# A change to a kernel

A Trainium2 kernel in raw Bass. Each change is traced through the code before it is run; then its result is given, and at the end why.

## The inputs

From the reference program:

~~~python
kernel_name = 'mk_lm_tower_d1_tok_ids768_r4_3c4454'
~~~

The reference program's inputs, by name, type and shape:

~~~text
x: int32 [2, 2048]
L0_tok_color_W: float32 [4, 64]
L0_tok_shape_W: float32 [4, 64]
L0_tok_quantity_W: float32 [4, 64]
L0_tok_special_W: float32 [6, 192]
L0_attn_norm1_w: float32 [192]
L0_attn_in_proj_w: float32 [192, 920]
L0_attn_conv_w: float32 [512, 4]
L0_attn_conv_b: float32 [512]
L0_attn_dt_bias: float32 [24]
L0_attn_A_log: float32 [24]
L0_attn_D: float32 [24]
L0_attn_out_proj_w: float32 [384, 192]
L0_attn_norm2_w: float32 [192]
L0_attn_w_gate: float32 [192, 768]
L0_attn_w_up: float32 [192, 768]
L0_attn_w_down: float32 [768, 192]
L0_ffn_gate_weight: float32 [8, 192]
L0_ffn_gate_bias: float32 [8]
L0_ffn_w1: float32 [8, 128, 192]
L0_ffn_w2: float32 [8, 192, 128]
L0_ffn_w3: float32 [8, 128, 192]
L0_ffn_sw1: float32 [128, 192]
L0_ffn_sw2: float32 [192, 128]
L0_ffn_sw3: float32 [128, 192]
~~~

## The kernel

This version passes the check below. Parts that the changes do not touch are left out, as marked.

~~~python
from contextlib import ExitStack
import concourse.bass as bass
from concourse import mybir
ALU = mybir.AluOpType
ACT = mybir.ActivationFunctionType
AX_X = mybir.AxisListType.X
F32 = mybir.dt.float32
F16 = mybir.dt.float16
BF16 = mybir.dt.bfloat16
I32 = mybir.dt.int32
NB = 2
L = 2048
Q = 128
NC = L // Q
D = 192
DH, DT = 128, D - 128
V = 70
DI = 384
NH, HD = 24, 16
NS = 64
KC = 4
NM = (DI + 2 * NS) // 128
DM = 768
# ... lines 24 to 30 stand in the diff
ZD = DI + NH
COL_X = ZD
COL_G = COL_X + NM * 128
COL_U = COL_G + DM
COL_E = COL_U + DM
# ... lines 36 to 47 stand in the diff
FAR = -12000.0
EMB_SCALE = float(D) ** 0.5
PRE_V, FRONT_V, BACK_V = 3, 11, 23
PRE_P, DECAY_P = 1, 7
def later(c):
    return not (isinstance(c, int) and c == 0)
class Steps:
    def __init__(self, per):
        self.per, self.n = per, 0
    def start(self):
        self.n = 0
    def next(self, c):
        self.n += 1
        return c * self.per + self.n
    def reached(self, c):
        return c * self.per + self.n
def program(nc, tokens, position, vocab_ids, table, weights, norms, conv_w, conv_b, shared_rows, d_skip, w_out, w_down,
            w2, identity, lower_ones, head_rows, pair_rows, spread_rows, out):
    with ExitStack() as ctx:
        def sb(name, shape, dt=F32):
            return ctx.enter_context(nc.sbuf_tensor(name, shape, dt))
        def sem(name):
            return ctx.enter_context(nc.semaphore(name))
# ... lines 71 to 85 left out
        at = 2 * NH + NE
# ... lines 87 to 90 left out
        dsk = sb("dsk", [128, KT])
        spread16 = sb("spread16", [128, KT, 2, 128], F16)
        wo = sb("wo", [128, DI // 128, D])
        wd = sb("wd", [128, NF, D])
        w2t = sb("w2t", [128, NE + 1, D])
        idf = sb("idf", [128, 128])
# ... lines 97 to 102 stand in the diff
        mrows, prows = pairs_of[:, 0], pairs_of[:, 1]
        mhalf = sb("mhalf", [128, 2])
# ... lines 105 to 119 left out
        xs = sb("xs", [128, NM, NB, Q])
# ... lines 121 to 125 left out
        dl = sb("dl", [128, NB, NH])
        dt_ = sb("dt_", [128, NB, NH])
        ap_ = sb("ap_", [128, NB, NH])
        ag_ = sb("ag_", [128, NB, NH])
        ac_ = sb("ac_", [128, NB, NH])
        am_ = sb("am_", [128, NB, NH])
# ... lines 132 to 152 stand in the diff
        ss = sb("ss", [128, NB])
        vv = sb("vv", [128, NB])
        rm = sb("rm", [128, NB])
        vn = sb("vn", [128, NB, D])
        v_h = sb("v_h", [128, 2, NB * Q], F16)
        v_l = sb("v_l", [128, NB * Q], F16)
# ... lines 159 to 186 left out
        NHH = 4
        hh = w_raw[:, 0:NHH * NB * Q].rearrange("p (s t) -> p s t", s=NHH)
        NWT = 3
        at = NHH * NB * Q
# ... lines 191 to 194 left out
        sums = nc.dram_tensor("sums", (NB, 2, 64, Q), F16, kind="Internal").ap()
        bank = [ctx.enter_context(nc.psum_tensor(f"bank{i}", [128, 512], F32)) for i in range(8)]
        p_pair = bank[0:2]
        p_out = bank[2:4]
        p_misc, p_d0, p_d1, p_y = bank[4:8]
        p_d = (p_d0, p_d1)
        in_first, in_small, in_w, in_late = sem("in_first"), sem("in_small"), sem("in_w"), sem("in_late")
        setup_v, setup_a, setup_p = sem("setup_v"), sem("setup_a"), sem("setup_p")
# ... lines 203 to 220 left out
        cum_done, eend_ready = sem("cum_done"), sem("eend_ready")
        cumx_done = [sem(f"cumx_done{i}") for i in range(2)]
        ecx_ready = [sem(f"ecx_ready{i}") for i in range(2)]
        g_done, gm_ready, bt_ready = sem("g_done"), sem("gm_ready"), sem("bt_ready")
        xt_done = [sem(f"xt_done{b}") for b in range(NB)]
        lj_high, lj_ready = sem("lj_high"), sem("lj_ready")
        xd_ready = [sem(f"xd_ready{b}") for b in range(NB)]
        xk_ready = sem("xk_ready")
        ri_in, sums_out = sem("ri_in"), sem("sums_out")
        NR = NB * NQ
        d_done = sem("d_done")
        e_ready = sem("e_ready")
# ... lines 233 to 238 stand in the diff
        sn_done = [sem(f"sn_done{b}") for b in range(NB)]
        s_decayed = [sem(f"s_decayed{b}") for b in range(NB)]
        s_ready = [sem(f"s_ready{b}") for b in range(NB)]
        y_sum = [sem(f"y_sum{b}") for b in range(NB)]
# ... lines 243 to 262 left out
        def settle(eng):
            eng.sem_inc(passed, 1)
# ... lines 265 to 274 left out
        def _(sp):
            def load_weights():
# ... lines 277 to 279 left out
                sp.dma_start(wt_raw[DT:128, part], weights[DH:D, part]).then_inc(in_w, 16)
                sp.dma_start(nrm[:], norms).then_inc(in_w, 16)
            def load_small():
# ... lines 283 to 286 left out
                for dst, src in small:
                    sp.dma_start(dst, src).then_inc(in_small, 16)
            def load(c):
                if later(c):
                    sp.wait_ge(onehot_ready, c)
                settle(sp)
                sp.dma_start(tok[:], tokens[:, bass.ds(c * Q, Q)].partition_broadcast(V)).then_inc(tokens_in, 16)
                if later(c):
                    sp.wait_ge(h0_ready, c)
                settle(sp)
                sp.dma_start(pos[:], position[bass.ds(c * Q, Q), :]).then_inc(position_in, 16)
            def sums_in_rows(c):
                if not later(c):
                    sp.wait_ge(setup_v, SETUP_V)
                sp.wait_ge(lj_ready, c + 1)
                settle(sp)
                sp.dma_start(sums.rearrange("b f r i -> r b f i"), lj[0:64]).then_inc(sums_out, 16)
                sp.wait_ge(sums_out, c * 16 + 16)
                settle(sp)
                if later(c):
                    sp.wait_ge(d_done, c * NR)
# ... lines 308 to 315 stand in the diff
                sp.dma_start(out[:, bass.ds(c * Q, Q), :].rearrange("b t d -> t b d"), acc[:]).then_inc(out_written, 16)
            def body(p, f, b):
# ... lines 318 to 325 left out
            sp.dma_start(ids[:], vocab_ids).then_inc(in_first, 16)
            sp.dma_start(tab[:], table).then_inc(in_first, 16)
            load(0)
            sp.dma_start(idf[:], identity).then_inc(in_first, 16)
# ... lines 330 to 332 left out
            sp.dma_start(w_raw[:, rest], weights[0:DH, rest]).then_inc(in_late, 16)
            sp.dma_start(wt_raw[0:DT, rest], weights[DH:D, rest]).then_inc(in_late, 16)
            sp.dma_start(wt_raw[DT:128, rest], weights[DH:D, rest]).then_inc(in_late, 16)
            sp.dma_start(wo[:], w_out).then_inc(in_late, 16)
            sp.dma_start(wd[:], w_down).then_inc(in_late, 16)
            sp.dma_start(w2t[:], w2).then_inc(in_late, 16)
            run(sp, body)
            sp.wait_ge(out_written, 16 * NC)
        @block.gpsimd
        def _(pool):
            pool.memset(mhalf[:], -0.5).then_inc(setup_p, 1)
            pool.memset(state[:], 0.0).then_inc(setup_p, 1)
            pool.memset(xr[:, :, :, 0:KC - 1], 0.0).then_inc(setup_p, 1)
            pool.memset(ones16[:], 1.0).then_inc(setup_p, 1)
            pool.memset(xd[:], 0.0).then_inc(setup_p, 1)
# ... lines 348 to 351 left out
            def rsqrt(c, ready, src, scale, bias, mid, dst, chain, steps, k, done):
                pool.wait_ge(ready, c + 1)
                settle(pool)
                pool.tensor_scalar(mid, src, scale, bias, ALU.mult, ALU.add).then_inc(chain, 1)
                pool.wait_ge(chain, c * steps + k)
                pool.tensor_tensor(dst, mid, mhalf[:], ALU.pow).then_inc(done, 1)
            def pre(c):
                rsqrt(c, stat_ready, mv[:, :, 1], 1.0 + 1e-6, 1e-11, var0[:], r0[:], pre_p, PRE_P, 1, r0_ready)
            def keep(c):
# ... lines 361 to 363 left out
                settle(pool)
                pool.tensor_copy(h0[:], h0_next[:]).then_inc(h0_copied, 1)
            def halo(c):
# ... lines 367 to 389 stand in the diff
            def gate(c, b):
                pool.wait_ge(y_sum[b], c + 1)
                pool.wait_ge(zs_ready[0], c + 1)
                pool.wait_ge(zs_ready[1], c + 1)
                pool.tensor_tensor(y[:, b], y[:, b], zs[:, :, b, :], ALU.mult).then_inc(y_ready[b], 1)
            def mixed(c):
                pool.wait_ge(back_a, c * 2 + 2)
                settle(pool)
                pool.tensor_scalar(vv[:], ss[:], 1.0 / D, 1e-6, ALU.mult, ALU.add).then_inc(back_p, 1)
                pool.wait_ge(back_p, c + 1)
                pool.tensor_tensor(rm[:], vv[:], mhalf[:], ALU.pow).then_inc(rm_ready, 1)
# ... lines 401 to 403 left out
            def steps_decay(c):
                decay_steps.start()
                pool.wait_ge(dl_ready, c + 1)
                if later(c):
                    pool.wait_ge(xd_ready[1], c)
                    pool.wait_ge(cum_done, c)
                pool.wait_ge(am_ready, c + 1)
                pool.tensor_tensor(dt_[:], am_[:], dl[:], ALU.add).then_inc(decay_p, 1)
                pool.wait_ge(decay_p, decay_steps.next(c))
                pool.tensor_tensor(ap_[:], dt_[:], aexp[:].unsqueeze(1).to_broadcast([128, NB, NH]), ALU.mult).then_inc(decay_p, 1)
                pool.wait_ge(decay_p, decay_steps.next(c))
                settle(pool)
                pool.tensor_scalar(ag_[:], ap_[:], DEAD, ROUND, ALU.min, ALU.add).then_inc(decay_p, 1)
# ... lines 417 to 420 left out
                pool.tensor_scalar(pa[:, :, 0:2, 0:HF], halves(ag_), ROUND, None, ALU.subtract).then_inc(decay_p, 1)
                pool.wait_ge(decay_p, decay_steps.next(c))
                pool.tensor_tensor(halves(ar_), halves(ac_), pa[:, :, 0:2, 0:HF], ALU.subtract).then_inc(decay_p, 1)
                pool.wait_ge(decay_p, decay_steps.next(c))
                settle(pool)
                pool.tensor_copy(pa[:, :, 0:2, 16:16 + HF], halves(ar_)).then_inc(decay_p, 1)
# ... lines 427 to 430 left out
            def experts(c, p):
                for e in range(NP):
                    pool.wait_ge(weighed, c * NP + e + 1)
                    if e == 0:
# ... lines 435 to 438 left out
                        pool.tensor_tensor(acc[:], wt_out[:, 0], h1[:], ALU.add).then_inc(acc_done, 1)
                    else:
                        pool.wait_ge(acc_done, c * NP + e)
                        pool.tensor_tensor(acc[:], acc[:], wt_out[:, e % NWT], ALU.add).then_inc(acc_done, 1)
                    if p is not None:
                        if e == 3:
                            halo(p)
            def norm2(b):
# ... lines 447 to 452 stand in the diff
                if f is not None:
                    decayed(f, 0)
                    keep(f)
                    gate(f, 0)
# ... lines 457 to 462 stand in the diff
                if f is not None:
                    decayed(f, 1)
# ... lines 465 to 474 left out
        def _(act):
# ... lines 476 to 554 left out
            def operands(c):
                act.wait_ge(cum_done, c + 1)
                if later(c):
                    act.wait_ge(d_done, c * NR)
                    act.wait_ge(sums_out, c * 16)
                for f in range(2):
                    ins = act.copy(lj[0:32, :, f, :], p_misc[32 * f:32 * (f + 1), 0:NB * Q].rearrange("p (b i) -> p b i", b=NB))
                ins.then_inc(lj_high, 1)
            def decays(c):
                act.wait_ge(lj_ready, c + 1)
# ... lines 565 to 571 stand in the diff
                    if later(c):
                        act.wait_ge(t1_ready[1], c)
                    act.activation(ecx[:, t], p_d[i][:, 0:(t.stop - t.start) * NB * Q]
                                   .rearrange("p (k b t) -> p k b t", b=NB, t=Q), ACT.Exp, scale=-1.0)\
                        .then_inc(ecx_ready[i], 1)
            def scan(c, b, between):
                for q in range(NQ):
                    if q in between:
                        between[q]()
                    r = b * NQ + q
                    act.wait_ge(d_done, c * NR + r + 1)
                    if later(c) or r - NER + 1 > 0:
                        act.wait_ge(m_ready, c * NR + r - NER + 1)
                    act.activation(er[:, r % NER], p_d[r % 2][:].rearrange("p (h i) -> p h i", h=HG), ACT.Exp)\
                        .then_inc(e_ready, 1)
            def mixed(c):
                act.wait_ge(m_out, c + 1)
                if later(c):
                    act.wait_ge(rm_ready, c)
                for b in range(NB):
                    if later(c):
                        act.wait_ge(back_a, c * 2)
                    act.activation(junk[:, b, :], p_out[0][:, b * D:(b + 1) * D], ACT.Square, accum_out=ss[:, b:b + 1])\
                        .then_inc(back_a, 1)
            def mixed_norm(c):
                act.wait_ge(rm_ready, c + 1)
                if later(c):
                    act.wait_ge(vt_done, c)
                for b in range(NB):
                    ins = act.activation(vn[:, b, :], p_out[0][:, b * D:(b + 1) * D], ACT.Copy, scale=rm[:, b:b + 1])
                ins.then_inc(vn_ready, 1)
# ... lines 603 to 664 left out
                split(b, vt_done, p_out[1], v_h, (gu_done, NF), v_hi_ready, v_hi_tail)
            def split_x(b):
# ... lines 667 to 673 stand in the diff
                if b is not None:
                    split_v(b)
# ... lines 676 to 705 left out
        def _(ve):
            pre_steps, front_steps, back_steps = Steps(PRE_V), Steps(FRONT_V), Steps(BACK_V)
            setup_steps = Steps(0)
            def setup_table():
                ve.wait_ge(in_first, 48)
                ve.tensor_scalar(tab_rest[:, 0, :], tab[:], EMB_SCALE, None, ALU.mult).then_inc(setup_v, 1)
                ve.wait_ge(setup_v, setup_steps.next(0))
                ve.tensor_copy(tab3[:, 0, :], tab_rest[:, 0, :]).then_inc(setup_v, 1)
                ve.wait_ge(setup_v, setup_steps.next(0))
                ve.tensor_tensor(tab_rest[:, 1, :], tab_rest[:, 0, :], tab3[:, 0, :], ALU.subtract).then_inc(setup_v, 1)
                ve.wait_ge(setup_v, setup_steps.next(0))
                ve.tensor_copy(tab3[:, 1, :], tab_rest[:, 1, :]).then_inc(setup_v, 1)
                ve.wait_ge(setup_v, setup_steps.next(0))
                ve.tensor_tensor(tab3[:, 2, :], tab_rest[:, 1, :], tab3[:, 1, :], ALU.subtract).then_inc(setup_v, 1)
                ve.wait_ge(setup_v, setup_steps.next(0))
            def setup_first():
                ve.wait_ge(in_small, 16 * N_SMALL)
                ve.wait_ge(setup_p, SETUP_P)
                ve.tensor_copy(spread16[0:64].rearrange('r k f c -> r k (f c)'), spread).then_inc(setup_v, 1)
# ... lines 725 to 737 stand in the diff
                ve.scalar_tensor_tensor(w_lo[:, 0:COL_G], w_raw[:, 0:COL_G], nrm[:, 0:1], w_hi[:, 0:COL_G],
                                        ALU.mult, ALU.subtract).then_inc(w_in_lo, 1)
                ve.scalar_tensor_tensor(wt_lo[:, 0:COL_G], wt_raw[:, 0:COL_G], nrm[:, 1:2], wt_hi[:, 0:COL_G],
# ... lines 741 to 748 stand in the diff
                ve.wait_ge(w_rest_hi, part + 1)
                m, x = slice(COL_G, COL_E), slice(COL_E, COLS)
                if part == 0:
                    ve.scalar_tensor_tensor(w_lo[:, m], w_raw[:, m], nrm[:, 2:3], w_hi[:, m],
                                            ALU.mult, ALU.subtract).then_inc(w_rest_lo, 1)
                elif part == 1:
                    ve.scalar_tensor_tensor(wt_lo[:, m], wt_raw[:, m], nrm[:, 3:4], wt_hi[:, m],
                                            ALU.mult, ALU.subtract).then_inc(w_rest_lo, 1)
# ... lines 757 to 800 left out
            def convolve_tap(c, m, k):
# ... lines 802 to 807 left out
                last = m == NM - 1 and k == KC - 1
                ve.scalar_tensor_tensor(xa[:, m], xr[:, m, :, k:k + Q], cw_[:, m, k:k + 1], xa[:, m], ALU.mult, ALU.add)\
                    .then_inc(xa_ready if last else front_v, 1)
# ... lines 811 to 814 left out
            def steps_dt(c):
                ve.wait_ge(dt_done, c + 1)
                if later(c):
                    ve.wait_ge(pab_ready, c)
                ve.tensor_tensor(dx[:], p_out[0][:, DT_AT:DT_AT + NB * NH].rearrange("p (b h) -> p b h", b=NB),
                                 dtb.unsqueeze(1).to_broadcast([128, NB, NH]), ALU.add).then_inc(dx_ready, 1)
                ve.wait_ge(dx_ready, c + 1)
                ve.scalar_tensor_tensor(dn[:], dx[:], -1.0, dx[:], ALU.mult, ALU.min).then_inc(dn_ready, 1)
# ... lines 823 to 830 stand in the diff
                    ve.wait_ge(d_done, c * NR)
                    ve.wait_ge(sums_out, c * 16)
                for f in range(2):
                    ins = ve.tensor_tensor(lj[32:64, :, f, :], p_misc[32 * f:32 * (f + 1), 0:NB * Q]
                                           .rearrange("p (b i) -> p b i", b=NB), lj[0:32, :, f, :], ALU.subtract)
                ins.then_inc(lj_ready, 1)
            def scaled_x(c, b):
                ve.wait_ge(xt_done[b], c + 1)
                ve.wait_ge(pab_ready, c + 1)
                if later(c):
                    ve.wait_ge(xw_ready[b], c)
                    ve.wait_ge(yq_done, c * NR)
                blocks = xd[:, b].rearrange("p (g o) (s d) -> p g (o s) d", o=2, s=2)[:, :, 0:4:3, :]
                ve.tensor_tensor(blocks, p_d[b][:, 0:DI].rearrange("p (g o d) -> p g o d", o=2, d=HD),
                                 dt_[:, b, :].rearrange("p (g o) -> p g o", o=2).unsqueeze(3)
                                 .to_broadcast([128, NH // 2, 2, HD]), ALU.mult).then_inc(xd_ready[b], 1)
            def scan(c, b, between):
                for q in range(NQ):
                    r = b * NQ + q
                    ve.wait_ge(e_ready, c * NR + r + 1)
                    if q == 0:
                        ve.wait_ge(gm_ready, c + 1)
# ... lines 853 to 870 stand in the diff
                if later(c):
                    ve.wait_ge(m_out, c)
                ve.tensor_tensor(y[:, b], p_y[:, 0:DI].rearrange("p (k i) -> p k i", k=KT), t1[:, b], ALU.add)\
                    .then_inc(y_sum[b], 1)
            def new_state(c, b):
                ve.wait_ge(sn_done[b], c + 1)
                ve.wait_ge(s_decayed[b], c + 1)
                ve.tensor_tensor(state[NS:128, b, :], state[NS:128, b, :], p_misc[NS:128, 0:DI], ALU.add).then_inc(s_ready[b], 1)
            def mixed(c):
                ve.wait_ge(vn_ready, c + 1)
                ve.wait_ge(h0_copied, c + 1)
                if later(c):
                    ve.wait_ge(h1_ready, c)
                ve.tensor_tensor(hm[:], p_out[0][:, 0:NB * D].rearrange("p (b d) -> p b d", b=NB), h0[:], ALU.add)\
                    .then_inc(hm_ready, 1)
# ... lines 886 to 918 left out
            def norm2(c):
                second_input(c)
                norm2_stats(c)
            def norm2_apply(c):
                ve.wait_ge(r2_ready, c + 1)
                if later(c):
                    ve.wait_ge(xnt_done, c)
                for b in range(NB):
                    ins = ve.tensor_scalar(xn[:, b, :], h1[:, b, :], mv2[:, b, 0:1], r2[:, b:b + 1], ALU.subtract, ALU.mult)
                ins.then_inc(xn_ready, 1)
# ... lines 929 to 1033 left out
            def body(p, f, b):
                def mixed_and_tokens():
                    if p is not None:
# ... lines 1037 to 1043 stand in the diff
                    split_v(b)
                else:
                    pre_onehot(p)
# ... lines 1047 to 1051 left out
                else:
                    pre_norm(p)
                    pre_apply(p)
                    if not later(p):
# ... lines 1056 to 1063 stand in the diff
                    norm2_apply(b)
                if b is not None:
# ... lines 1066 to 1099 left out
        def _(pe):
            def split_products(out_, cols, hi, lo, toks, weights_first):
                parts = ((w_hi[:, cols], hi[:, 0, toks]), (wt_hi[:, cols], hi[:, 1, toks]), (w_hi[:, cols], lo[:, toks]),
# ... lines 1103 to 1145 left out
            def project_in_x(c):
                pe.wait_ge(u_hi_ready, c + 1)
                pe.wait_ge(u_hi_tail, c + 1)
                pe.wait_ge(u_lo_ready, c + 1)
                pe.wait_ge(u_lo_tail, c + 1)
                if later(c):
                    pe.wait_ge(e_ready, c * NR)
                settle(pe)
                for i in range(2):
                    for j in range(2):
                        col = COL_X + (2 * i + j) * 128
                        ins = split_products(p_d[i][:, j * NB * Q:(j + 1) * NB * Q], slice(col, col + 128),
                                             u_h, u_l, slice(0, NB * Q), True)
                    ins.then_inc(x_done[i], 1)
            def project_in_z(c):
                if later(c):
                    pe.wait_ge(y_sum[1], c)
                    pe.wait_ge(s_ready[1], c)
# ... lines 1164 to 1170 left out
            def scan_operands(c):
# ... lines 1172 to 1178 left out
                for b in range(NB):
                    for m in range(KT):
                        ins = pe.transpose(p_d[b][:, m * 128:(m + 1) * 128], xs[:, m, b, :], idf[:])
                    ins.then_inc(xt_done[b], 1)
                for b in range(NB):
                    pe.matmul(p_y[:, b * Q:(b + 1) * Q], bc[:, b, :], xs[:, KT, b, :], start=True, stop=True)
                for b in range(NB):
                    ins = pe.transpose(p_y[:, 256 + b * 128:256 + (b + 1) * 128], bc[:, b, :], idf[:])
# ... lines 1187 to 1193 stand in the diff
                settle(pe)
                for b in range(NB):
                    for i, part in enumerate((pa, pb)):
                        pe.matmul(p_misc[:, b * Q:(b + 1) * Q], part[:, b].rearrange("p f r -> p (f r)"), upper16[:],
                                  start=(i == 0), stop=(i == 1))
                o = p_misc[:, 256:256 + NB * NH]
                pe.matmul(o, ones16[:], pa[:, :, 0:2, 0:HF], start=True, stop=False)
                pe.matmul(o, ones16[:], pa[:, :, 0:2, 16:16 + HF], start=False, stop=False)
                pe.matmul(o, ones16[:], pb[:, :, 0:2, 16:16 + HF], start=False, stop=True)
# ... lines 1203 to 1209 stand in the diff
                pe.wait_ge(xd_ready[1], c + 1)
                settle(pe)
                for k, halves in enumerate(((0,), (0, 1), (1,))):
                    for f in halves:
                        ins = pe.matmul(p_d[k // 2][:, k % 2 * NB * Q:(k % 2 + 1) * NB * Q], spread16[:, k, f, :],
                                        lj[:, :, f, :], start=(f == halves[0]), stop=(f == halves[-1]))
                    if k >= 1:
# ... lines 1217 to 1235 stand in the diff
                    pe.wait_ge(gm_ready, c + 1)
# ... lines 1237 to 1260 stand in the diff
                    pe.wait_ge(u_lo_tail, p + 1)
                if b == 1:
                    pe.wait_ge(s_ready[0], c + 1)
# ... lines 1264 to 1272 stand in the diff
                pe.wait_ge(t1_ready[b], c + 1)
                settle(pe)
                pe.matmul(p_misc[:, 0:DI], bt[:, b, :], xw[:, b, :], start=True, stop=True).then_inc(sn_done[b], 1)
# ... lines 1276 to 1288 left out
            def turn_v(c):
                pe.wait_ge(vn_ready, c + 1)
                if later(c):
                    pe.wait_ge(out_sum, c * 2)
                transpose_channels(p_out[1], vn, vt_done)
# ... lines 1294 to 1331 left out
            def experts(c, p):
# ... lines 1333 to 1354 left out
                for e in range(NX):
# ... lines 1356 to 1359 left out
                    o, col = p_pair[e % 2], COL_E + e * 2 * NI
                    split_products(o[:, 0:NB * Q], slice(col, col + NI), x_h, x_l, slice(0, NB * Q), True)
                    split_products(o[:, NB * Q:2 * NB * Q], slice(col + NI, col + 2 * NI), x_h, x_l,
                                   slice(0, NB * Q), True).then_inc(h13_done, 1)
# ... lines 1364 to 1372 left out
                        if e == 7:
                            sums_on_channels(p)
# ... lines 1375 to 1387 stand in the diff
                    state_share(f, 0)
                if b is not None:
                    swiglu(b, p)
                else:
                    pre_embed(p)
                    pre_turn(p)
                def tokens_steps_and_turn():
                    if p is not None:
# ... lines 1396 to 1402 stand in the diff
                    if b is None:
                        project_dt(p, None)
                    project_in_x(p)
                if f is not None:
                    state_share(f, 1)
                if b is not None:
                    experts(b, p)
                elif p is not None:
                    project_in_z(p)
                    running_sums(p)
                    scan_operands(p)
                    sums_on_channels(p)
# ... lines 1415 to 1421 stand in the diff
           L0_attn_out_proj_w, L0_attn_norm2_w, L0_attn_w_gate, L0_attn_w_up, L0_attn_w_down, L0_ffn_gate_weight,
           L0_ffn_gate_bias, L0_ffn_w1, L0_ffn_w2, L0_ffn_w3, L0_ffn_sw1, L0_ffn_sw2, L0_ffn_sw3):
    import numpy as np
    import concourse.bacc as bacc
    from concourse.bass_utils import run_bass_kernel_spmd
    f32 = np.float32
# ... lines 1428 to 1430 left out
    head_rows = np.zeros((64, HF), f32)
    for g in range(4):
        for h in range(HF):
            head_rows[16 * g + h, h] = 1.0
    spread_rows = np.zeros((64, KT, 2, 128), f32)
    for channel in range(DI):
# ... lines 1437 to 1443 stand in the diff
                      for part in (n[0:DH], np.concatenate([n[DH:D], n[DH:D]]))], axis=1)
    ids = np.arange(64)
    features = np.concatenate([L0_tok_color_W[ids // 16], L0_tok_shape_W[ids % 16 // 4], L0_tok_quantity_W[ids % 4]],
                              axis=1)
    z, xbc, dt = np.split(np.asarray(L0_attn_in_proj_w), [DI, 2 * DI + 2 * NS], axis=1)
    columns = [z, dt, xbc, L0_attn_w_gate, L0_attn_w_up, np.transpose(L0_ffn_sw1), np.transpose(L0_ffn_sw3)]
# ... lines 1450 to 1470 left out
    for name, a in arrays.items():
        arrays[name] = a = np.ascontiguousarray(a)
        args.append(nc.dram_tensor(name, a.shape, mybir.dt.from_np(a.dtype), kind="ExternalInput").ap())
    args.append(nc.dram_tensor("out", (NB, L, D), F32, kind="ExternalOutput").ap())
# ... lines 1475 to 1477 left out
~~~

## The check

Each version is built for the chip and then run in the instruction-level simulator with its race detector on. The run must end, and the outputs must be finite and agree with the reference within bounds. A version can fail by a data race, a semaphore race, a deadlock, NaN or inf, wrong values, a read of memory that it has not written, or a refusal by the build. The simulator fills memory that was never written with NaN and refuses most reads of bytes that still belong to an earlier tile. The race detector takes semaphore waits and drains, with what follows from them, as order. Queue order serves between TensorE's matmuls and transposes, except in the row-tile case below; on another engine it does not order a compute instruction's write after an earlier compute instruction's read, whatever the distance. It also counts as data races, when nothing orders them, two engines on one PSUM bank and 32-partition quadrant, reads included; two matmuls from different row tiles of one tiling mode into one bank and quadrant; and two Pool instructions in which different Q7 cores both read or both write the same 16 partitions, the cores being counted from each operand's start partition. A wait on an engine's compute instruction covers its earlier compute instructions. Most reads of SBUF or PSUM bytes last written under another tensor's name are refused, padding included.

## Change 1, to the kernel above

~~~diff
--- before.py
+++ after.py
@@ -24,7 +24,8 @@
 NF = DM // 128
 NE, NI = 8, 128
 NG, GE = 4, 2
-HG = 4
+HG = 8
+QB = Q // 2
 DT_AT = 64
 NQ = NH // HG
 KT = DI // 128
@@ -36,12 +37,13 @@
 COL_R = COL_E + (NE + 1) * 2 * NI
 COLS = COL_R + NE
 HF = NH // 2
-UNITS = ((0, 2, 4, 6), (1, 3, 5, 7), (8, 10, 9, 11), (12, 14, 13, 15), (16, 18, 20, 22), (17, 19, 21, 23))
-assert sorted(h for unit in UNITS for h in unit) == list(range(NH)) and len(UNITS) == NQ
-def unit_heads(q):
-    heads = sorted(UNITS[q])
-    step = heads[1] - heads[0]
-    return heads, step
+def unit_parts(q):
+    parts = []
+    for f in range(2):
+        heads = range(max(q * HG, f * HF), min((q + 1) * HG, (f + 1) * HF))
+        if len(heads):
+            parts.append((f, heads[0] - f * HF, heads[0] - q * HG, len(heads)))
+    return parts
 STEP = 1.0 / 16
 ROUND = 1.5 * 2.0 ** 23 * STEP
 DEAD = 88.0
@@ -97,6 +99,8 @@
         upper = sb("upper", [128, 128])
         upper16 = sb("upper16", [128, 128], F16)
         after16 = sb("after16", [128, 128], F16)
+        ones_first = sb("ones_first", [128, 128], F16)
+        after_first = sb("after_first", [128, 128], F16)
         ones16 = sb("ones16", [128, 128], F16)
         hrows = sb("hrows", [NS, HF])
         pairs_of = sb("pairs_of", [128, 2, Q])
@@ -132,21 +136,24 @@
         ar_ = sb("ar_", [128, NB, NH])
         pa = sb("pa", [128, NB, 4, 32], F16)
         pb = sb("pb", [128, NB, 4, 32], F16)
-        ends = sb("ends", [128, 2, NB, NH])
-        eend, wend = ends[:, 0], ends[:, 1]
+        ends = sb("ends", [128, 4, NB, NH])
+        eend, wend, emid, wmid = (ends[:, k] for k in range(4))
         ecx = sb("ecx", [128, KT, NB, Q])
         lj = sb("lj", [128, NB, 2, 128], F16)
-        ri = sb("ri", [128, NB, 2, HF, Q], F16)
-        gm = sb("gm", [128, NB, Q])
+        ri = sb("ri", [128, NB, 2, HF, QB], F16)
+        gd = sb("gd", [128, NB, QB])
+        gx = sb("gx", [128, NB, QB])
         bt = sb("bt", [128, NB, 128])
         xd = sb("xd", [128, NB, NH, 2 * HD])
         xk = sb("xk", [128, KT, NB, Q])
         xw = sb("xw", [128, NB, DI])
+        xm = sb("xm", [128, NB, DI])
         NER = 4
-        er = sb("er", [128, NER, HG, Q])
-        mr = sb("mr", [128, NER, HG, Q])
+        er = sb("er", [128, NER, HG, QB])
+        mr = sb("mr", [128, NER, HG, QB])
         t1 = sb("t1", [128, NB, KT, Q])
         state = sb("state", [128, NB, DI])
+        middle = sb("middle", [128, NB, DI])
         y = sb("y", [128, NB, KT, Q])
         hm = sb("hm", [128, NB, D])
         junk = sb("junk", [128, NB, D], BF16)
@@ -233,6 +240,8 @@
         m_ready = sem("m_ready")
         yq_done = sem("yq_done")
         xw_ready = [sem(f"xw_ready{b}") for b in range(NB)]
+        xm_ready = [sem(f"xm_ready{b}") for b in range(NB)]
+        s_middle = [sem(f"s_middle{b}") for b in range(NB)]
         yi_done = [sem(f"yi_done{b}") for b in range(NB)]
         t1_ready = [sem(f"t1_ready{b}") for b in range(NB)]
         t1_sum = [sem(f"t1_sum{b}") for b in range(NB)]
@@ -308,8 +317,11 @@
                 settle(sp)
                 for b in range(NB):
                     for f in range(2):
-                        sp.dma_start(ri[HF:HF + 4, b, f, :, :],
-                                     sums[b, f].rearrange("(g r) i -> g r i", g=4)[:, 0:HF, :]).then_inc(ri_in, 16)
+                        for half in range(2):
+                            row = 16 * half + HF
+                            sp.dma_start(ri[row:row + 4, b, f, :, :],
+                                         sums[b, f].rearrange("(g r) i -> g r i", g=4)
+                                         [:, 0:HF, half * QB:(half + 1) * QB]).then_inc(ri_in, 16)
             def store(c):
                 sp.wait_ge(out_sum, c * 2 + 2)
                 settle(sp)
@@ -367,23 +379,36 @@
                 pool.wait_ge(xa_ready, c + 1)
                 settle(pool)
                 pool.tensor_copy(xr[:, :, :, 0:KC - 1], xr[:, :, :, Q:Q + KC - 1]).then_inc(halo_kept, 1)
+            def weighted(c, b, dst, weights):
+                blocks = xd[:, b].rearrange("p (g o) (s d) -> p g (o s) d", o=2, s=2)[:, :, 0:4:3, :]
+                return pool.tensor_tensor(dst[:, b].rearrange("p (g o d) -> p g o d", o=2, d=HD), blocks,
+                                          weights[:, b, :].rearrange("p (g o) -> p g o", o=2).unsqueeze(3)
+                                          .to_broadcast([128, NH // 2, 2, HD]), ALU.mult)
+            def scaled_state(b, dst, factor):
+                return pool.tensor_tensor(dst[:, b, :].rearrange("n (h p) -> n h p", h=NH),
+                                          state[:, b, :].rearrange("n (h p) -> n h p", h=NH),
+                                          factor[:, b, :].unsqueeze(2).to_broadcast([128, NH, HD]), ALU.mult)
+            def to_middle(c, b):
+                pool.wait_ge(eend_ready, c + 1)
+                if later(c):
+                    pool.wait_ge(s_ready[b], c)
+                    pool.wait_ge(yi_done[b], c)
+                settle(pool)
+                scaled_state(b, middle, emid).then_inc(s_middle[b], 1)
+                pool.wait_ge(xd_ready[b], c + 1)
+                weighted(c, b, xm, wmid).then_inc(xm_ready[b], 1)
             def weighted_x(c, b):
                 pool.wait_ge(eend_ready, c + 1)
                 pool.wait_ge(xd_ready[b], c + 1)
                 if later(c):
                     pool.wait_ge(sn_done[b], c)
-                blocks = xd[:, b].rearrange("p (g o) (s d) -> p g (o s) d", o=2, s=2)[:, :, 0:4:3, :]
-                pool.tensor_tensor(xw[:, b].rearrange("p (g o d) -> p g o d", o=2, d=HD), blocks,
-                                   wend[:, b, :].rearrange("p (g o) -> p g o", o=2).unsqueeze(3)
-                                   .to_broadcast([128, NH // 2, 2, HD]), ALU.mult).then_inc(xw_ready[b], 1)
+                weighted(c, b, xw, wend).then_inc(xw_ready[b], 1)
             def decayed(c, b):
                 pool.wait_ge(eend_ready, c + 1)
                 pool.wait_ge(yi_done[b], c + 1)
                 if later(c):
                     pool.wait_ge(s_ready[b], c)
-                sv_ = state[:, b, :].rearrange("n (h p) -> n h p", h=NH)
-                pool.tensor_tensor(sv_, sv_, eend[:, b, :].unsqueeze(2).to_broadcast([128, NH, HD]), ALU.mult)\
-                    .then_inc(s_decayed[b], 1)
+                scaled_state(b, state, eend).then_inc(s_decayed[b], 1)
                 pool.wait_ge(t1_ready[b], c + 1)
                 pool.wait_ge(xk_ready, c + 1)
                 pool.tensor_tensor(t1[:, b], t1[:, b], xk[:, :, b, :], ALU.add).then_inc(t1_sum[b], 1)
@@ -447,6 +472,7 @@
                 rsqrt(b, stat2_ready, mv2[:, :, 1], 1.0, 1e-5, var2[:], r2[:], front_p, 1, 1, r2_ready)
             def body(p, f, b):
                 if f is not None:
+                    to_middle(f, 0)
                     weighted_x(f, 0)
                 if b is not None:
                     mixed(b)
@@ -457,6 +483,7 @@
                 if p is not None:
                     pre(p)
                 if f is not None:
+                    to_middle(f, 1)
                     weighted_x(f, 1)
                 if b is not None:
                     norm2(b)
@@ -565,7 +592,7 @@
                 if later(c):
                     act.wait_ge(s_decayed[1], c)
                     act.wait_ge(xw_ready[1], c)
-                act.activation(ends[:], p_misc[:, 256:256 + 2 * NB * NH].rearrange("p (k b h) -> p k b h", k=2, b=NB),
+                act.activation(ends[:], p_misc[:, 256:256 + 4 * NB * NH].rearrange("p (k b h) -> p k b h", k=4, b=NB),
                                ACT.Exp, scale=-1.0).then_inc(eend_ready, 1)
                 for i, t in ((0, slice(0, 2)), (1, slice(2, KT))):
                     act.wait_ge(cumx_done[i], c + 1)
@@ -667,7 +694,9 @@
                 split(b, xnt_done, p_out[1], x_h, (h13_done, NX), x_hi_ready, x_hi_tail)
             def body(p, f, b):
                 if f is not None:
-                    scan(f, 0, {} if b is None else {2: lambda: mixed(b), 4: lambda: mixed_norm(b)})
+                    scan(f, 0, {} if b is None else {2: lambda: mixed(b)})
+                    if b is not None:
+                        mixed_norm(b)
                 elif b is not None:
                     mixed(b)
                     mixed_norm(b)
@@ -725,13 +754,27 @@
                 ve.wait_ge(setup_v, setup_steps.next(0))
                 ve.tensor_copy(upper16[:], upper[:]).then_inc(setup_v, 1)
                 ve.wait_ge(setup_v, setup_steps.next(0))
+                ve.memset(upper16[0:QB, QB:Q], 0.0).then_inc(setup_v, 1)
+                ve.wait_ge(setup_v, setup_steps.next(0))
                 ve.tensor_scalar(after16[:], upper[:], -1.0, 1.0, ALU.mult, ALU.add).then_inc(setup_v, 1)
                 ve.wait_ge(setup_v, setup_steps.next(0))
+                ve.tensor_scalar(after_first[0:QB], upper[0:QB], -1.0, 1.0, ALU.mult, ALU.add).then_inc(setup_v, 1)
+                ve.wait_ge(setup_v, setup_steps.next(0))
+                ve.memset(after_first[QB:Q], 0.0).then_inc(setup_v, 1)
+                ve.wait_ge(setup_v, setup_steps.next(0))
+                ve.memset(ones_first[0:QB], 1.0).then_inc(setup_v, 1)
+                ve.wait_ge(setup_v, setup_steps.next(0))
+                ve.memset(ones_first[QB:Q], 0.0).then_inc(setup_v, 1)
+                ve.wait_ge(setup_v, setup_steps.next(0))
+                ve.memset(gx[QB:Q], 0.0).then_inc(setup_v, 1)
+                ve.wait_ge(setup_v, setup_steps.next(0))
                 ve.memset(pa[:], 0.0).then_inc(setup_v, 1)
                 ve.wait_ge(setup_v, setup_steps.next(0))
                 ve.memset(pb[:], 0.0).then_inc(setup_v, 1)
                 ve.wait_ge(setup_v, setup_steps.next(0))
                 ve.memset(pa[0:1, :, 0:2, HF:HF + 4], -1.0).then_inc(setup_v, 1)
+                ve.wait_ge(setup_v, setup_steps.next(0))
+                ve.memset(pa[QB:QB + 1, :, 0:2, 16 + HF:32], -1.0).then_inc(setup_v, 1)
                 ve.wait_ge(setup_v, setup_steps.next(0))
                 ve.wait_ge(in_w, 64)
                 ve.wait_ge(w_in_hi, 2)
@@ -741,8 +784,8 @@
                                         ALU.mult, ALU.subtract).then_inc(w_in_lo, 1)
             def setup_exponents(b):
                 for f in range(2):
-                    ve.tensor_copy(ri[0:64, b, f], hrows[:].unsqueeze(2).to_broadcast([64, HF, Q])).then_inc(setup_v, 1)
-                    ve.tensor_copy(ri[64:128, b, f], mrows[64:128, :].unsqueeze(1).to_broadcast([64, HF, Q])).then_inc(setup_v, 1)
+                    ve.tensor_copy(ri[0:64, b, f], hrows[:].unsqueeze(2).to_broadcast([64, HF, QB])).then_inc(setup_v, 1)
+                    ve.tensor_copy(ri[64:128, b, f], mrows[64:128, 0:QB].unsqueeze(1).to_broadcast([64, HF, QB])).then_inc(setup_v, 1)
                     ve.tensor_copy(lj[64:128, b, f], prows[64:128, :]).then_inc(setup_v, 1)
             def setup_rest(part):
                 ve.wait_ge(in_late, 96)
@@ -823,8 +866,13 @@
                 ve.tensor_scalar(am_[:], dx[:], 0.0, None, ALU.max).then_inc(am_ready, 1)
             def masked_g(c):
                 ve.wait_ge(bt_ready, c + 1)
-                ve.tensor_tensor(gm[:], p_y[:, 0:NB * Q].rearrange("p (b i) -> p b i", b=NB),
-                                 upper[:].unsqueeze(1).to_broadcast([128, NB, Q]), ALU.mult).then_inc(gm_ready, 1)
+                if later(c):
+                    ve.wait_ge(yi_done[1], c)
+                g = p_y[:, 0:NB * Q].rearrange("p (b i) -> p b i", b=NB)
+                for half in (slice(0, QB), slice(QB, Q)):
+                    ve.tensor_tensor(gd[half], g[half, :, half], upper[half, half].unsqueeze(1).to_broadcast([QB, NB, QB]),
+                                     ALU.mult)
+                ve.tensor_copy(gx[0:QB], g[0:QB, :, QB:Q]).then_inc(gm_ready, 1)
             def operands(c):
                 ve.wait_ge(lj_high, c + 1)
                 if later(c):
@@ -853,18 +901,18 @@
                     if later(c) or r - NER + 1 > 0:
                         ve.wait_ge(yq_done, c * NR + r - NER + 1)
                     ve.scalar_tensor_tensor(mr[:, r % NER], er[:, r % NER], 1.0,
-                                            gm[:, b, :].unsqueeze(1).to_broadcast([128, HG, Q]), ALU.min, ALU.mult)\
+                                            gd[:, b, :].unsqueeze(1).to_broadcast([128, HG, QB]), ALU.min, ALU.mult)\
                         .then_inc(m_ready, 1)
                     if q in between:
                         between[q]()
-                    if q == (2, 5)[b]:
-                        ve.wait_ge(yi_done[b], c + 1)
-                        ve.wait_ge(ecx_ready[0], c + 1)
-                        ve.wait_ge(ecx_ready[1], c + 1)
-                        if later(c):
-                            ve.wait_ge(y_sum[b], c)
-                        ve.tensor_tensor(t1[:, b], p_misc[:, 0:DI].rearrange("p (k i) -> p k i", k=KT), ecx[:, :, b, :],
-                                         ALU.mult).then_inc(t1_ready[b], 1)
+            def from_state(c, b):
+                ve.wait_ge(yi_done[b], c + 1)
+                ve.wait_ge(ecx_ready[0], c + 1)
+                ve.wait_ge(ecx_ready[1], c + 1)
+                if later(c):
+                    ve.wait_ge(y_sum[b], c)
+                ve.tensor_tensor(t1[:, b], p_misc[:, 0:DI].rearrange("p (k i) -> p k i", k=KT), ecx[:, :, b, :],
+                                 ALU.mult).then_inc(t1_ready[b], 1)
             def scanned(c, b):
                 ve.wait_ge(t1_sum[b], c + 1)
                 ve.wait_ge(yq_done, c * NR + (b + 1) * NQ)
@@ -1037,7 +1085,10 @@
                         pre_onehot(p)
                     mixed(b)
                 if f is not None:
-                    scan(f, 0, {} if b is None else {3: mixed_and_tokens})
+                    scan(f, 0, {})
+                    from_state(f, 0)
+                    if b is not None:
+                        mixed_and_tokens()
                 elif b is not None:
                     mixed(b)
                 if b is not None:
@@ -1056,8 +1107,12 @@
                         setup_first()
                     pre_split(p)
                 if f is not None:
-                    scan(f, 1, {} if b is None else {1: lambda: norm2(b), 3: lambda: norm2_apply(b),
-                                                     4: lambda: None if p is None else steps_dt(p)})
+                    scan(f, 1, {} if b is None else {1: lambda: norm2(b)})
+                    if b is not None:
+                        norm2_apply(b)
+                        if p is not None:
+                            steps_dt(p)
+                    from_state(f, 1)
                 elif b is not None:
                     second_input(b)
                     norm2_stats(b)
@@ -1187,7 +1242,7 @@
                 ins.then_inc(g_done, 1)
             def running_sums(c):
                 if not later(c):
-                    pe.wait_ge(setup_v, 11)
+                    pe.wait_ge(setup_v, 18)
                     pe.wait_ge(setup_p, SETUP_P)
                 pe.wait_ge(pab_ready, c + 1)
                 pe.wait_ge(zs_ready[1], c + 1)
@@ -1203,7 +1258,13 @@
                 o = p_misc[:, 256 + NB * NH:256 + 2 * NB * NH]
                 pe.matmul(o, after16[:], pa[:, :, 0:2, 0:HF], start=True, stop=False)
                 pe.matmul(o, after16[:], pa[:, :, 0:2, 16:16 + HF], start=False, stop=False)
-                pe.matmul(o, after16[:], pb[:, :, 0:2, 16:16 + HF], start=False, stop=True).then_inc(cum_done, 1)
+                pe.matmul(o, after16[:], pb[:, :, 0:2, 16:16 + HF], start=False, stop=True)
+                for k, of in enumerate((ones_first, after_first), 2):
+                    o = p_misc[:, 256 + k * NB * NH:256 + (k + 1) * NB * NH]
+                    pe.matmul(o, of[:], pa[:, :, 0:2, 0:HF], start=True, stop=False)
+                    pe.matmul(o, of[:], pa[:, :, 0:2, 16:16 + HF], start=False, stop=False)
+                    ins = pe.matmul(o, of[:], pb[:, :, 0:2, 16:16 + HF], start=False, stop=True)
+                ins.then_inc(cum_done, 1)
             def sums_on_channels(c):
                 pe.wait_ge(lj_ready, c + 1)
                 pe.wait_ge(xd_ready[0], c + 1)
@@ -1217,19 +1278,29 @@
                         ins.then_inc(cumx_done[k - 1], 1)
             def exponents(c, r):
                 b, q = divmod(r, NQ)
-                f = q // (NQ // 2)
                 if r == 0 and not later(c):
                     pe.wait_ge(setup_v, SETUP_V)
                 if r == 0:
-                    pe.wait_ge(ri_in, c * 64 + 64)
+                    pe.wait_ge(ri_in, c * 128 + 128)
                 if r < 2:
                     pe.wait_ge(ecx_ready[r], c + 1)
                 else:
                     pe.wait_ge(e_ready, c * NR + r - 1)
-                heads, step = unit_heads(q)
-                of = slice(heads[0] - f * HF, heads[-1] - f * HF + 1, step)
-                pe.matmul(p_d[r % 2][:].rearrange("p (h i) -> p h i", h=HG), lj[:, b, f, :], ri[:, b, f, of, :],
-                          start=True, stop=True).then_inc(d_done, 1)
+                exponent = p_d[r % 2][:].rearrange("p (h i) -> p h i", h=HG)
+                for f, first, at, n in unit_parts(q):
+                    ins = pe.matmul(exponent[:, at:at + n], lj[:, b, f, :], ri[:, b, f, first:first + n, :], start=True, stop=True)
+                ins.then_inc(d_done, 1)
+            def masked_products(c, r):
+                b, q = divmod(r, NQ)
+                pe.wait_ge(m_ready, c * NR + r + 1)
+                settle(pe)
+                for half in (slice(0, QB), slice(QB, Q)):
+                    for odd in range(2):
+                        for j in range(odd, HG, 2):
+                            row = j // 2 * 32
+                            ins = pe.matmul(p_y[row:row + 32, q * Q + half.start:q * Q + half.stop], xd[half, b, q * HG + j, :],
+                                            mr[half, r % NER, j, :], start=(odd == 0), stop=(odd == 1))
+                ins.then_inc(yq_done, 1)
             def scan(c, b, between, p=None):
                 if b == 0:
                     pe.wait_ge(eend_ready, c + 1)
@@ -1237,24 +1308,20 @@
                     pe.wait_ge(bt_ready, c + 1)
                 else:
                     pe.wait_ge(y_sum[0], c + 1)
-                for first in range(0, NQ, 2):
-                    for q in (first, first + 1):
-                        if b * NQ + q + 2 < NR:
-                            exponents(c, b * NQ + q + 2)
-                    for q in (first, first + 1):
-                        r = b * NQ + q
-                        pe.wait_ge(m_ready, c * NR + r + 1)
-                        heads, _ = unit_heads(q)
-                        for h in UNITS[q]:
-                            row = h * HD % 128 // 32 * 32
-                            k = h * HD // 128
-                            ins = pe.matmul(p_y[row:row + 32, k * Q:(k + 1) * Q], xd[:, b, h, :],
-                                            mr[:, r % NER, heads.index(h), :], start=(h % 2 == 0), stop=(h % 2 == 1))
-                        ins.then_inc(yq_done, 1)
-                    if first == 0:
-                        state_read(c, b, p)
-                    if first + 1 in between:
-                        between[first + 1]()
+                first = b * NQ
+                if b == 0:
+                    exponents(c, first + 2)
+                else:
+                    exponents(c, first + 1)
+                    exponents(c, first + 2)
+                masked_products(c, first)
+                masked_products(c, first + 1)
+                state_read(c, b, p)
+                if b == 0:
+                    exponents(c, first + 3)
+                if between is not None:
+                    between()
+                masked_products(c, first + 2)
             def state_read(c, b, p):
                 if p is not None:
                     pe.wait_ge(u_lo_ready, p + 1)
@@ -1264,9 +1331,14 @@
                 if later(c):
                     pe.wait_ge(s_ready[b], c)
                 settle(pe)
+                pe.wait_ge(s_middle[b], c + 1)
+                pe.wait_ge(xm_ready[b], c + 1)
                 for k in range(KT):
-                    ins = pe.matmul(p_misc[:, k * Q:(k + 1) * Q], state[:, b, k * 128:(k + 1) * 128], xs[:, KT, b, :],
-                                    start=True, stop=True)
+                    of = slice(k * 128, (k + 1) * 128)
+                    pe.matmul(p_misc[:, k * Q:k * Q + QB], state[:, b, of], xs[:, KT, b, 0:QB], start=True, stop=True)
+                    o = p_misc[:, k * Q + QB:(k + 1) * Q]
+                    pe.matmul(o, middle[:, b, of], xs[:, KT, b, QB:Q], start=True, stop=False)
+                    ins = pe.matmul(o, xm[:, b, of], gx[:, b, :], start=False, stop=True)
                 ins.then_inc(yi_done[b], 1)
             def state_share(c, b):
                 pe.wait_ge(xw_ready[b], c + 1)
@@ -1375,13 +1447,13 @@
                 down(NX - 2)
                 down(NX - 1)
             def body(p, f, b):
+                if f is not None:
+                    exponents(f, 0)
+                    exponents(f, 1)
                 if b is not None:
                     project_out(b)
                 if f is not None:
-                    exponents(f, 0)
-                    exponents(f, 1)
-                if f is not None:
-                    scan(f, 0, {} if b is None else {3: lambda: turn_v(b)})
+                    scan(f, 0, None if b is None else lambda: turn_v(b))
                 elif b is not None:
                     turn_v(b)
                 if f is not None:
@@ -1396,7 +1468,7 @@
                         project_dt(p, b)
                     turn_x(b)
                 if f is not None:
-                    scan(f, 1, {} if b is None else {3: tokens_steps_and_turn}, p)
+                    scan(f, 1, None if b is None else tokens_steps_and_turn, p)
                 elif b is not None:
                     turn_x(b)
                 if p is not None:
@@ -1415,7 +1487,7 @@
             pe.wait_ge(in_first, 48)
             run(pe, body)
 N_SMALL = 8
-SETUP_V = 11 + 6 * NB
+SETUP_V = 18 + 6 * NB
 SETUP_P = 8
 def kernel(x, L0_tok_color_W, L0_tok_shape_W, L0_tok_quantity_W, L0_tok_special_W, L0_attn_norm1_w,
            L0_attn_in_proj_w, L0_attn_conv_w, L0_attn_conv_b, L0_attn_dt_bias, L0_attn_A_log, L0_attn_D,
@@ -1437,7 +1509,7 @@
         half, head = divmod(channel // HD, HF)
         spread_rows[head::16, channel // 128, half, channel % 128] = 1.0
     token, pair = np.arange(Q)[None, :], np.arange(Q // 2)[:, None]
-    pair_rows = np.stack([np.where(token < 2 * pair, f32(FAR), f32(0)), token // 2 == pair], axis=1).astype(f32)
+    pair_rows = np.stack([np.where(token < 2 * (pair % (QB // 2)), f32(FAR), f32(0)), token // 2 == pair], axis=1).astype(f32)
     shared_rows = np.concatenate([L0_attn_dt_bias, L0_attn_A_log, L0_ffn_gate_bias,
                                   np.tril(np.ones((NE, NE), f32), -1).ravel(), np.tril(np.ones((NG, NG), f32), -1).ravel()])
     norms = np.stack([part for n in (np.asarray(L0_attn_norm1_w), np.asarray(L0_attn_norm2_w))
~~~

### Trace

1. Hunks in order.
 - Constants: HG 4→8, QB=64, so NQ=3 and NR=6. `unit_parts` replaces `UNITS`.
 - Buffers: `ones_first`, `after_first`, `ends` with 4 slices, `ri` halved, `gm`→`gd`/`gx`, `xm`, `middle`; `er`/`mr` become [128,4,8,64].
 - Semaphores `xm_ready` and `s_middle`.
 - SP: eight `ri` transfers, 128 per chunk.
 - Pool: `to_middle`, and shared helpers.
 - ACT: `ends` from 192 columns; `mixed_norm` moves after the scan.
 - DVE: seven more setup instructions, `masked_g` by halves, `from_state` split out of `scan`.
 - PE: `running_sums` gains two groups; `exponents` by parts; new `masked_products`; a reordered `scan`; `state_read` with three matmuls per k; `exponents(f, 0/1)` ahead of `project_out`.
 - Constants: SETUP_V=18+6·NB, `pair % 32`.

2. Unit tables. For q=0, `unit_parts` gives (0,0,0,8). For q=1 it gives (0,8,0,4) and (1,0,4,4). For q=2 it gives (1,4,0,8). Eight heads of 64 columns fill 512 fp32, one bank. In q=1 both matmuls have `start=True`; the second clears bits, but nothing accumulates on the first, and its data stays. Shapes agree.

3. Setup counts. New incremented DVE instructions: `upper16` block, `after_first` twice, `ones_first` twice, `gx`, `pa` row 64. That is 7, so 11+7=18, matching `pe.wait_ge(setup_v, 18)`. `ones_first`, `after_first` and `gx[QB:Q]` are fully written before that count or before `gm_ready`.

4. Running sums. With `upper16[0:64, 64:128]` zero, the sums restart at token 64. Rows 12..15 of `lj` become -1 for tokens below 64, and rows 28..31 -1 from 64 on, because `pa[64, ..., 28:32]` is -1. SP writes `ri` rows 12..15 from columns 0:64 and rows 28..31 from 64:128. The mask repeats with `pair % 32`. Eight transfers of 16 give 128, and PE waits `c * 128 + 128`. The values agree.

5. End decays. Groups k=0..3 end at column 256+4·48=448, inside bank `p_misc`. Each finishes before the next `start=True`. `after_first` for token ≥64 gives sum 0 and weight 1, and `gx[64:128]`=0 removes those rows. Multiplying by the in-half `ecx` then gives the cross-half part correctly.

6. Is `state` overwritten by Pool while `to_middle` still reads it? `decayed` has `pool.wait_ge(yi_done[b], c + 1)`, and PE reaches that increment only after `pe.wait_ge(s_middle[b], c + 1)`. The same chain protects `middle` and `xm`: `to_middle` waits `yi_done[b]` at c. `ends` is rewritten after `xw_ready[1]` and `s_decayed[1]`, later Pool instructions than its reads. Ordered.

7. `masked_g`: each `tensor_tensor` has one PSUM input and one SBUF input, starting at partition 0 or 64. The two have no increment, but the following copy's `gm_ready` covers them. `gd` is rewritten after `bt_ready`, which follows PE work queued after the last `m_ready` wait; `gx` after `yi_done[1]`. No fault.

8. Deadlock for b=0: PE issues exponents r=0,1, then r=2 after `e_ready` 1, products 0 and 1, the state read, r=3, then `turn_v`. `turn_v` needs `vn_ready`, which ACT gives after exponential r=2, and that has its `d_done`. For b=1, r=4 needs `e_ready` 3 and r=5 needs 4; both precede the between callback, so DVE can finish q=2 and reach `norm2_apply`. The printed waits show no cycle. Parts of the callback are left out.

9. `masked_products`, first trip r=0, q=0. Stationary `xd[half, b, q * HG + j, :]` is [64, 32]; moving `mr[half, r % NER, j, :]` is [64, 64]; output is `p_y[row:row + 32, q * Q + half.start:...]`. The first half starts at partition 0, the second at 64. The Trainium skill's tensor-engine page says the row position follows the operands' SBUF start partition, so these are row tiles 0 and 64, both K=64, M=32: one tiling mode.
 Order for half 0: j=0,2,4,6 (rows 0,32,64,96), then j=1,3,5,7 on the same rows. Half 1 repeats it from row tile 64.

10. Do the two halves meet in one bank and quadrant? j=1 of half 0 writes `p_y[0:32, 0:64]`. Four matmuls later j=0 of half 1 writes `p_y[0:32, 64:128]`. Both lie in bank 7, quadrant 0; the columns differ, but the bank is the same. j=7 of half 0 and j=6 of half 1 meet likewise in quadrant 3.

11. Does anything order them? `pe.wait_ge(m_ready, c * NR + r + 1)` and `settle(pe)` stand before the loop. Inside there is neither a wait nor an increment; only the last matmul has `.then_inc(yq_done, 1)`. Queue order is all that remains, and it does not serve across row tiles. The Trainium skill's PSUM page says different row tiles cannot access one bank at the same time, that software must synchronise them, and that such writes raise the collision error. The removed code had `xd[:, b, h, :]`, K=128 throughout, so only one row tile existed.

12. Values in that bank: each pair is start then accumulate within its quadrant, and half 1's `start=True` clears bits of finished columns only. Wrong sums would not arise from the flags. Middle trip r=2 (q=2, columns 256:384) and last trip r=5 repeat the same unordered pattern.

13. Space: `ri` gives back 6144 bytes; `xm` and `middle` add 3072 each; the two masks add 512 and `ends` 768. The growth is small.

14. Weighing: arithmetic, counts, write-after-read chains and waits hold on the printed lines. The one fault is steps 9–11, certain on every schedule from the first scanned unit: row tiles 0 and 64 write bank `p_y`, same quadrants, with no semaphore between. The forecast is a data race reported as a PSUM conflict.

Verdict before the run: it fails with a data race (chance of passing: 6 in 100).

### Result

The version failed with a data race.

~~~text
PsumBankConflict: PSUM bank conflict (core 0): PE WRITE(bank7) and the earlier PE WRITE(bank7) both use PSUM bank 7, partitions 0-31, and nothing orders them: the earlier instruction is PE instruction #94 and engine PE is only synchronized with PE instructions through #86. PSUM collision: two Tensor Engine matmuls from different row tiles (stationary operands at SBUF partitions 0 and 64, tiling mode 64x32) write the same PSUM bank quadrant (partitions 0-31 and 0-31) without ordering. The PE array runs different row tiles of one tiling mode concurrently; on trn2 this is NRT error 1004 (PSUM_COLLISION) at 4 or more fp32 columns per matmul and silently wrong sums at 1-2 columns.
Prior Instruction I-2711 :  PE Matmult out=[dt.float32@bank7_set:[[512, 32], [1, 64]]] in=[dt.float32@mr_set+64:[[2048, 64], [1, 64]], dt.float32@xd_set+32:[[1536, 64], [1, 32]]] start_tensor_calc=False stop_tensor_calc=True tile_size=(64, 32) tile_position=(0, 0) 
Current Instruction I-2715 :  PE Matmult out=[dt.float32@bank7_set+64:[[512, 32], [1, 64]]] in=[dt.float32@mr_set+131072:[[2048, 64], [1, 64]], dt.float32@xd_set+98304:[[1536, 64], [1, 32]]] start_tensor_calc=True stop_tensor_calc=False tile_size=(64, 32) tile_position=(64, 0) 
~~~

## Why change 1 failed

Another version passed the same check. Against the failing version (the hunks that bear on the fault; 2 others are left out):

~~~diff
--- before.py
+++ after.py
@@ -238,7 +238,7 @@
         d_done = sem("d_done")
         e_ready = sem("e_ready")
         m_ready = sem("m_ready")
-        yq_done = sem("yq_done")
+        yh_done, yq_done = sem("yh_done"), sem("yq_done")
         xw_ready = [sem(f"xw_ready{b}") for b in range(NB)]
         xm_ready = [sem(f"xm_ready{b}") for b in range(NB)]
         s_middle = [sem(f"s_middle{b}") for b in range(NB)]
@@ -1290,18 +1290,24 @@
                 for f, first, at, n in unit_parts(q):
                     ins = pe.matmul(exponent[:, at:at + n], lj[:, b, f, :], ri[:, b, f, first:first + n, :], start=True, stop=True)
                 ins.then_inc(d_done, 1)
-            def masked_products(c, r):
-                b, q = divmod(r, NQ)
-                pe.wait_ge(m_ready, c * NR + r + 1)
+            def masked_products(c, units, half, place):
+                pe.wait_ge(m_ready, c * NR + units[-1] + 1)
+                if place == 1:
+                    pe.wait_ge(yh_done, c * 4 + (0, 2, 3, 5).index(units[0]) + 1)
                 settle(pe)
-                for half in (slice(0, QB), slice(QB, Q)):
+                rows = slice(half * QB, (half + 1) * QB)
+                for r in units:
+                    b, q = divmod(r, NQ)
                     for odd in range(2):
                         for j in range(odd, HG, 2):
-                            row = j // 2 * 32
-                            ins = pe.matmul(p_y[row:row + 32, q * Q + half.start:q * Q + half.stop], xd[half, b, q * HG + j, :],
-                                            mr[half, r % NER, j, :], start=(odd == 0), stop=(odd == 1))
-                ins.then_inc(yq_done, 1)
-            def scan(c, b, between, p=None):
+                            row, col = j // 2 * 32, q * Q + half * QB
+                            ins = pe.matmul(p_y[row:row + 32, col:col + QB], xd[rows, b, q * HG + j, :],
+                                            mr[rows, r % NER, j, :], start=(odd == 0), stop=(odd == 1))
+                if place == 0:
+                    ins.then_inc(yh_done, 1)
+                else:
+                    ins.then_inc(yq_done, len(units))
+            def scan(c, b, between, last, p=None):
                 if b == 0:
                     pe.wait_ge(eend_ready, c + 1)
                     pe.wait_ge(gm_ready, c + 1)
@@ -1314,14 +1320,17 @@
                 else:
                     exponents(c, first + 1)
                     exponents(c, first + 2)
-                masked_products(c, first)
-                masked_products(c, first + 1)
+                masked_products(c, (first, first + 1), 0, 0)
                 state_read(c, b, p)
+                masked_products(c, (first, first + 1), 1, 1)
                 if b == 0:
                     exponents(c, first + 3)
                 if between is not None:
                     between()
-                masked_products(c, first + 2)
+                masked_products(c, (first + 2,), 1, 0)
+                if last is not None:
+                    last()
+                masked_products(c, (first + 2,), 0, 1)
             def state_read(c, b, p):
                 if p is not None:
                     pe.wait_ge(u_lo_ready, p + 1)
~~~

The cause is `masked_products`: it cuts the contraction with `for half in (slice(0, QB), slice(QB, Q))`. The stationary `xd[half, b, q * HG + j, :]` therefore starts at partition 0 for one half and 64 for the other, giving two row tiles of 64x32 mode. Both halves write `p_y[row:row + 32, ...]`, which is bank 7.

I-2711 is j=1 of the first half: `mr_set+64`, tile (0, 0), partitions 0-31, columns 0:64. I-2715 is j=0 of the second half: tile (64, 0), the same partitions, columns 64:128. No wait stands between them, and the only increment follows the last matmul. The deciding rule stands in the message and on the Trainium skill's PSUM page: different row tiles must not access one bank and quadrant at once. The removed products used `xd[:, b, h, :]`, 128 partitions and so one row tile.

The repair takes one half per call. The first half issued increments `yh_done`; the other waits `c * 4 + (0, 2, 3, 5).index(units[0]) + 1`, which makes 1 to 4 per chunk. Adjacent groups meet on the same half. This is real ordering by a completion semaphore, so a cure.

A chip would be harmed: the PSUM page reports error 1004 at 4 or more columns, and these matmuls have 64.

The trace in hindsight. The forecast was right, by the real cause. Steps 9 to 11 decided it, and step 10 names the very pair: j=1 of the first half, then "Four matmuls later" j=0 of the second, as I-2711 and I-2715 are.

Step 13 is false in "`ends` 768": that is its new total. From 2·48·4 = 384 to 4·48·4 = 768 bytes, it adds 384.

Step 7 rests partly on left-out lines, since the writer of `bt_ready` is not printed; step 8 says itself that parts of the callback are missing. The printed hunks of the passing version leave the masks, setup counts and `to_middle` alone, so its pass supports steps 2 to 7 as far as the two hunks not shown leave them alone too; it reorders `scan`, so step 8's exact order was not run to the end.

To carry over. When a change splits a matmul's contraction over partition halves, work out each half's row tile, and check that a wait on a completion semaphore or an explicit drain separates different row tiles of one tiling mode that write the same PSUM bank and quadrant, even at disjoint columns.
